# A change to a kernel

A Trainium2 kernel in Tile. Each change is traced through the code before it is run; then its result is given, and at the end why.

## The inputs

The reference program's inputs, by name, type and shape:

~~~text
L0_attn_x: float32 [4, 1024, 256]
L0_attn_wq: float32 [256, 256]
L0_attn_w_down: float32 [256, 128]
L0_attn_wk_up: float32 [128, 256]
L0_attn_wv_up: float32 [128, 256]
L0_attn_wo: float32 [256, 256]
L0_ffn_q_nw: float32 [255, 256]
L0_ffn_q_nb: float32 [255]
L0_ffn_q_w1: float32 [256, 256, 16]
L0_ffn_q_b1: float32 [256, 16]
L0_ffn_q_w2: float32 [256, 16, 256]
L0_ffn_q_b2: float32 [256, 256]
L0_ffn_k_nw: float32 [255, 256]
L0_ffn_k_nb: float32 [255]
L0_ffn_k_w1: float32 [256, 256, 16]
L0_ffn_k_b1: float32 [256, 16]
L0_ffn_k_w2: float32 [256, 16, 256]
L0_ffn_k_b2: float32 [256, 256]
L0_ffn_v_nw: float32 [255, 256]
L0_ffn_v_nb: float32 [255]
L0_ffn_v_w1: float32 [256, 256, 16]
L0_ffn_v_b1: float32 [256, 16]
L0_ffn_v_w2: float32 [256, 16, 256]
L0_ffn_v_b2: float32 [256, 256]
L0_ffn_f_nw: float32 [255, 256]
L0_ffn_f_nb: float32 [255]
L0_ffn_f_w1: float32 [256, 256, 16]
L0_ffn_f_b1: float32 [256, 16]
L0_ffn_f_w2: float32 [256, 16, 256]
L0_ffn_f_b2: float32 [256, 256]
~~~

## The kernel

This version passes the check below.

~~~python
import math
from contextlib import ExitStack
import numpy as np
import concourse.bacc as bacc
import concourse.bass as bass
import concourse.tile as tile
from concourse import mybir
from concourse._compat import with_exitstack
from concourse.bass_utils import run_bass_kernel_spmd
from concourse.bass_types import dram_disjoint_views
from concourse.masks import make_identity, make_upper_triangular
F32 = mybir.dt.float32
BF16 = mybir.dt.bfloat16
I32 = mybir.dt.int32
AF = mybir.ActivationFunctionType
ALU = mybir.AluOpType
AX = mybir.AxisListType
PSUM = bass.MemoryType.PSUM
DRAM = bass.MemoryType.DRAM
P = 128
B, T, E = 4, 1024, 256
NTOK = B * T
NT = NTOK // P
TPB = T // P
KC = E // P
DEPTH = 8
NODES = 2**DEPTH - 1
LEAVES = 2**DEPTH
LW = 16
EPB = P // LW
NBLK = LEAVES // EPB
BLK_LEVEL = 5
NGRP = (NTOK - NBLK) // P + NBLK
GCOL = 64
NSLOT = NGRP * P
FFFS = ("q", "k", "v", "f")
XW = E + len(FFFS)
WROW = E + KC * P + 1
H = 16
HD = E // H
HPAD = 32
LAT = E // 2
PAGE = 64
NEG = -1.0e30
C_JC, C_G, C_B, C_N2, C_EID, C_PID = 0, 32, 96, 128, 256, 257
C_COLS = 258
def bc(ap, axis, n):
    v = ap.unsqueeze(axis)
    shape = list(v.shape)
    shape[axis] = n
    return v.to_broadcast(shape)
@with_exitstack
def macaron_kernel(ctx: ExitStack, tc: tile.TileContext, a: dict, out: bass.AP):
    nc = tc.nc
    const = ctx.enter_context(tc.tile_pool(name="const", bufs=1))
    resid = ctx.enter_context(tc.tile_pool(name="resid", bufs=1))
    dram = ctx.enter_context(tc.tile_pool(name="dram", bufs=1, space=DRAM))
    pbig = ctx.enter_context(tc.tile_pool(name="pbig", bufs=3, space=PSUM))
    psm = ctx.enter_context(tc.tile_pool(name="psm", bufs=2, space=PSUM))
    n_big = [0]
    def big(shape):
        n_big[0] += 1
        return pbig.tile(shape, F32, tag="big", name=f"big{n_big[0]}")
    def sm(shape):
        n_big[0] += 1
        return psm.tile(shape, F32, tag="sm", name=f"sm{n_big[0]}")
    xres = resid.tile([P, NT, E], F32, name="xres")
    xn = resid.tile([P, NT, XW], F32, name="xn")
    ident = const.tile([P, P], F32, name="ident")
    make_identity(nc, ident)
    tri = const.tile([P, P], BF16, name="tri")
    make_upper_triangular(nc, tri, 1.0, diag=False)
    ones = const.tile([P, P], BF16, name="ones")
    nc.gpsimd.memset(ones, 1.0)
    cst = const.tile([P, C_COLS], F32, name="cst")
    nc.sync.dma_start(cst, a["cst"])
    blk_i = const.tile([P, NBLK], BF16, name="blk_i")
    nc.vector.tensor_copy(blk_i, cst[:, C_B : C_B + NBLK])
    node2 = const.tile([P, P], BF16, name="node2")
    nc.vector.tensor_copy(node2, cst[:, C_N2 : C_N2 + P])
    nwT = const.tile([P, KC, len(FFFS), NODES], F32, name="nwT")
    negnb = const.tile([P, len(FFFS), NODES], F32, name="negnb")
    with tc.tile_pool(name="nodes", bufs=2) as np_:
        nb = np_.tile([P, len(FFFS), NODES], F32, name="nb", bufs=1)
        for f, nm in enumerate(FFFS):
            nc.scalar.dma_start(nb[:, f, :], a[f"{nm}_nb"].partition_broadcast(P))
            pt = sm([P, KC, 2 * P])
            for r in range(2):
                n = min(P, NODES - r * P)
                nw = np_.tile([P, E], F32, name="nw")
                nc.sync.dma_start(nw[:n], a[f"{nm}_nw"][r * P : r * P + n, :])
                for c in range(KC):
                    nc.tensor.transpose(
                        pt[:, c, r * P : r * P + n], nw[:n, c * P : (c + 1) * P], ident[:n, :n]
                    )
            nc.vector.tensor_copy(nwT[:, :, f, :], pt[:, :, :NODES])
        nc.vector.tensor_scalar_mul(negnb, nb, -1.0)
    wcat = [dram.tile([NBLK * P, WROW], F32, name=f"wcat_{nm}") for nm in FFFS]
    xs, osrt = [], []
    for nm in FFFS[:3]:
        xs.append(dram.tile([NSLOT, XW], F32, name=f"xs_{nm}"))
        osrt.append(dram.tile([NSLOT, E], F32, name=f"os_{nm}"))
    xs.append(xs[0])
    osrt.append(osrt[0])
    zero = const.tile([P, XW], F32, name="zero")
    nc.vector.memset(zero, 0.0)
    for i in range(3):
        nc.scalar.dma_start(xs[i].rearrange("(g p) c -> p g c", p=P), bc(zero, 1, NGRP))
    def pack_weights(f, wp):
        nm = FFFS[f]
        nc.scalar.dma_start(wcat[f][:, :E], a[f"{nm}_w2"].rearrange("n l d -> (n l) d"))
        b1 = wp.tile([NBLK, P], F32, name=f"b1_{nm}", tag="b1")
        nc.sync.dma_start(b1, a[f"{nm}_b1"].rearrange("(b e) l -> b (e l)", e=EPB))
        pb = sm([P, NBLK])
        nc.tensor.transpose(pb, b1, ident[:NBLK, :NBLK])
        nb_half = P // EPB
        for hf in range(LEAVES // P):
            w1 = wp.tile([P, E, LW], F32, name=f"w1_{nm}{hf}", tag="w1")
            nc.sync.dma_start(w1, a[f"{nm}_w1"][hf * P : (hf + 1) * P])
            wt = wp.tile([P, nb_half, KC * P + 1], F32, name=f"wt_{nm}{hf}", tag="wt")
            nc.scalar.copy(
                wt[:, :, KC * P], pb[:, hf * nb_half : (hf + 1) * nb_half]
            )
            for c in range(KC):
                dst = wt[:, :, c * P : (c + 1) * P].rearrange("p b (e l) -> p l b e", l=LW)
                for l0 in range(0, LW, 4):
                    pw = sm([P, 4, P])
                    for l in range(4):
                        nc.tensor.transpose(pw[:, l, :], w1[:, c * P : (c + 1) * P, l0 + l], ident)
                    nc.scalar.copy(
                        dst[:, l0 : l0 + 4], pw.rearrange("p l (b e) -> p l b e", e=EPB)
                    )
            r0 = hf * nb_half * P
            nc.sync.dma_start(
                wcat[f][r0 : r0 + nb_half * P, E:].rearrange("(b p) c -> p b c", p=P), wt
            )
    def mean_var(pool, src, n, nm):
        mv = pool.tile([P, n, 2], F32, name=nm, tag=nm)
        for i in range(n):
            st = pool.tile([P, 6], F32, name=f"{nm}_st", tag="bn_st")
            nc.vector.bn_stats(st, src[:, i, :])
            nc.vector.bn_aggr(mv[:, i, :], st)
        return mv
    def layernorm(pool, dst, src, n):
        mv = mean_var(pool, src, n, "ln_mv")
        r = pool.tile([P, n], F32, name="ln_r", tag="ln_r")
        nc.vector.tensor_scalar_add(r, mv[:, :, 1], 1e-5)
        nc.scalar.activation(r, r, AF.Sqrt)
        nc.vector.reciprocal(r, r)
        for i in range(n):
            nc.vector.tensor_scalar(
                dst[:, i, :], src[:, i, :], mv[:, i, 0:1], r[:, i : i + 1], ALU.subtract, ALU.mult
            )
    def sd_norm(pool, dst, n):
        mv = mean_var(pool, dst, n, "sd_mv")
        r = pool.tile([P, n], F32, name="sd_r", tag="sd_r")
        nc.scalar.activation(r, mv[:, :, 1], AF.Sqrt, scale=E / (E - 1.0))
        nc.vector.tensor_scalar_add(r, r, 1e-5)
        nc.scalar.activation(r, r, AF.Sqrt)
        nc.vector.reciprocal(r, r)
        for i in range(n):
            nc.vector.tensor_scalar(
                dst[:, i, :], dst[:, i, :], mv[:, i, 0:1], r[:, i : i + 1], ALU.subtract, ALU.mult
            )
    def transposed(pool, src, nm, bufs=None):
        pt = sm([P, KC, P])
        for c in range(KC):
            nc.tensor.transpose(pt[:, c, :], src[:, c * P : (c + 1) * P], ident)
        dst = pool.tile([P, KC, P], F32, name=nm, tag=nm, bufs=bufs)
        nc.scalar.copy(dst, pt)
        return dst
    TB = 4
    def decide(pool, bits, i, t, f0, nf):
        xT = transposed(pool, xn[:, t, :], "xT")
        pl = big([P, 2, 512])
        for half in range((nf + 1) // 2):
            f, n = f0 + 2 * half, min(2, nf - 2 * half)
            for c in range(KC):
                nc.tensor.matmul(
                    pl[:, half, : n * NODES],
                    xT[:, c, :],
                    nwT[:, c, f : f + n, :],
                    start=(c == 0),
                    stop=(c == KC - 1),
                )
            nc.vector.tensor_tensor(
                bits[:, i, 2 * half : 2 * half + n, :],
                pl[:, half, : n * NODES].rearrange("p (f n) -> p f n", n=NODES),
                negnb[:, f : f + n, :],
                ALU.is_gt,
            )
    def follow(pool, bits, t, f0, nf, oh, leaf):
        n = TB * nf
        bt = bits.rearrange("p t f n -> p (t f) n")
        heap = pool.tile([P, n, 2 * P], BF16, name="heap", tag="heap")
        nc.vector.tensor_copy(heap[:, :, 3], bt[:, :, 0])
        nc.vector.tensor_scalar(heap[:, :, 2], bt[:, :, 0], -1.0, 1.0, ALU.mult, ALU.add)
        for d in range(1, DEPTH - 1):
            w = 2**d
            child = heap[:, :, 2 * w : 4 * w].rearrange("p n (w s) -> p n w s", s=2)
            par = heap[:, :, w : 2 * w]
            nc.vector.tensor_tensor(child[:, :, :, 1], par, bt[:, :, w - 1 : 2 * w - 1], ALU.mult)
            nc.vector.tensor_tensor(child[:, :, :, 0], par, child[:, :, :, 1], ALU.subtract)
        last = pool.tile([P, n, P], BF16, name="last", tag="last")
        nc.vector.tensor_tensor(last, bt[:, :, P - 1 : 2 * P - 1], bc(node2, 1, n), ALU.add)
        nc.vector.tensor_tensor(last, last, heap[:, :, P : 2 * P], ALU.mult)
        lf = pool.tile([P, n], F32, name="lf", tag="lf")
        nc.vector.tensor_reduce(lf, last, AX.X, ALU.add)
        hot = heap[:, :, NBLK : 2 * NBLK]
        nc.vector.tensor_copy(
            oh[:, t : t + TB].rearrange("p t f b -> p (t f) b"), hot
        )
        num = pool.tile([P, n, NBLK], BF16, name="num", tag="num")
        nc.vector.tensor_tensor(num, hot, bc(blk_i, 1, n), ALU.mult)
        blk = pool.tile([P, n], F32, name="blk", tag="blk")
        nc.vector.tensor_reduce(blk, num, AX.X, ALU.add)
        nc.vector.tensor_copy(leaf[:, t : t + TB, :], lf.rearrange("p (t f) -> p t f", f=nf))
        nc.vector.scalar_tensor_tensor(
            xn[:, t : t + TB, E + f0 : E + f0 + nf],
            blk.rearrange("p (t f) -> p t f", f=nf),
            -float(EPB),
            lf.rearrange("p (t f) -> p t f", f=nf),
            ALU.mult,
            ALU.add,
        )
    def place(pool, nf, oh, slot, gidx):
        acc = pool.tile([P, NT + 1, nf, NBLK], BF16, name="acc")
        nc.vector.memset(acc[:, 0], 0.0)
        for t in range(NT):
            nc.vector.tensor_tensor(acc[:, t + 1], acc[:, t], oh[:, t], ALU.add)
        pc = sm([P, nf, NBLK])
        nc.tensor.matmul(pc, ones, acc[:, NT], start=True, stop=True)
        cnt = pool.tile([P, nf, NBLK], F32, name="cnt")
        nc.vector.tensor_copy(cnt, pc)
        for f in range(nf):
            m1 = pool.tile([P, NBLK, NT], BF16, name="m1", tag="m1")
            nc.vector.tensor_tensor(
                m1, bc(cnt[:, f, :], 2, NT), bc(cst[:, C_JC : C_JC + NT], 1, NBLK), ALU.is_gt
            )
            ng = pool.tile([P, NBLK], F32, name="ng", tag="ng")
            nc.vector.tensor_reduce(ng, m1, AX.X, ALU.add)
            gend = pool.tile([P, NBLK], F32, name="gend", tag="gend")
            onesf = cst[:, C_B + 1 : C_B + 2].to_broadcast([P, NBLK])
            nc.vector.tensor_tensor_scan(gend, onesf, ng, 0.0, ALU.mult, ALU.add)
            first = pool.tile([P, NBLK], F32, name="first", tag="first")
            nc.vector.tensor_sub(first, gend, ng)
            nc.vector.tensor_scalar_mul(first, first, float(P))
            m2 = pool.tile([P, GCOL, NBLK], BF16, name="m2", tag="m2")
            nc.vector.tensor_tensor(
                m2, bc(cst[:, C_G : C_G + GCOL], 2, NBLK), bc(gend, 1, GCOL), ALU.is_ge
            )
            gb = pool.tile([P, GCOL], F32, name="gb", tag="gb")
            nc.vector.tensor_reduce(gb, m2, AX.X, ALU.add)
            nc.vector.tensor_scalar(gb, gb, float(NBLK - 1), float(P), ALU.min, ALU.mult)
            nc.vector.tensor_scalar(
                gidx[:, f, :], gb, cst[:, C_PID : C_PID + 1], None, ALU.add
            )
            pr = big([P, 2, NT // 2, NBLK])
            for h in range(2):
                ts_ = slice(h * NT // 2, (h + 1) * NT // 2)
                nc.tensor.matmul(pr[:, h], tri, oh[:, ts_, f, :], start=True, stop=False)
                nc.tensor.matmul(pr[:, h], ones, acc[:, ts_, f, :], start=False, stop=True)
            row = pool.tile([P, NT, NBLK], F32, name="row", tag="row")
            nc.vector.tensor_tensor(
                row, pr.rearrange("p h t b -> p (h t) b"), bc(first, 1, NT), ALU.add
            )
            nc.vector.tensor_tensor(row, row, oh[:, :, f, :], ALU.mult)
            sf = pool.tile([P, NT], F32, name="sf", tag="sf")
            nc.vector.tensor_reduce(sf, row, AX.X, ALU.add)
            nc.vector.tensor_copy(slot[:, f, :], sf)
    def scatter(fs, slot):
        views = {f: dram_disjoint_views(xs[f], NT) for f in fs}
        for t in range(NT):
            for i, f in enumerate(fs):
                nc.gpsimd.indirect_dma_start(
                    out=views[f][t],
                    out_offset=bass.IndirectOffsetOnAxis(ap=slot[:, i, t : t + 1], axis=0),
                    in_=xn[:, t, :],
                    in_offset=None,
                )
    def leaves(pool, f, gidx, func):
        def load(g):
            xg = pool.tile([P, XW], F32, name="xg", tag="xg", bufs=4)
            nc.sync.dma_start(xg, xs[f][g * P : (g + 1) * P, :])
            wg = pool.tile([P, WROW], F32, name="wg", tag="wg", bufs=6)
            nc.gpsimd.indirect_dma_start(
                out=wg,
                out_offset=None,
                in_=wcat[f],
                in_offset=bass.IndirectOffsetOnAxis(ap=gidx[:, g : g + 1], axis=0),
            )
            pa = big([P, 2, 4, P])
            for c in range(KC):
                nc.tensor.transpose(pa[:, 0, c, :], xg[:, c * P : (c + 1) * P], ident)
            nc.tensor.transpose(
                pa[:, 0, KC, :], xg[:, E + f : E + f + 1].to_broadcast([P, P]), ident
            )
            xT = pool.tile([P, KC + 1, P], F32, name="xgT", tag="xgT", bufs=3)
            nc.vector.tensor_copy(xT, pa[:, 0, : KC + 1, :])
            return wg, pa, xT
        def hidden(wg, pa, xT):
            ph = pa[:, 1, 0, :]
            for c in range(KC):
                nc.tensor.matmul(
                    ph,
                    wg[:, E + c * P : E + (c + 1) * P],
                    xT[:, c, :],
                    start=(c == 0),
                    stop=(c == KC - 1),
                )
            hid = pool.tile([P, P], F32, name="hid", tag="hid", bufs=3)
            nc.scalar.activation(hid, ph, func, bias=wg[:, WROW - 1 : WROW])
            nc.vector.scalar_tensor_tensor(
                hid, xT[:, KC, :], cst[:, C_EID : C_EID + 1], hid, ALU.is_equal, ALU.mult
            )
            return wg, hid
        def result(g, wg, hid):
            po = sm([P, E])
            nc.tensor.matmul(po, hid, wg[:, :E], start=True, stop=True)
            og = pool.tile([P, E], F32, name="og", tag="og", bufs=4)
            nc.scalar.copy(og, po)
            nc.sync.dma_start(osrt[f][g * P : (g + 1) * P, :], og)
        loaded, hid = {}, {}
        for g in range(NGRP + 2):
            if g < NGRP:
                loaded[g] = load(g)
            if 0 <= g - 1 < NGRP:
                hid[g - 1] = hidden(*loaded.pop(g - 1))
            if g >= 2:
                result(g - 2, *hid.pop(g - 2))
    def fetch(pool, f, i, t, slot, leaf, nm, bufs=3):
        y = pool.tile([P, E], F32, name=f"y_{nm}", tag=f"y_{nm}", bufs=bufs)
        nc.gpsimd.indirect_dma_start(
            out=y,
            out_offset=None,
            in_=osrt[f],
            in_offset=bass.IndirectOffsetOnAxis(ap=slot[:, i, t : t + 1], axis=0),
        )
        b2 = pool.tile([P, E], F32, name=f"b2_{nm}", tag=f"b2_{nm}", bufs=bufs)
        nc.gpsimd.indirect_dma_start(
            out=b2,
            out_offset=None,
            in_=a[f"{FFFS[f]}_b2"],
            in_offset=bass.IndirectOffsetOnAxis(ap=leaf[:, t, i : i + 1], axis=0),
        )
        return y, b2
    def score(pool, qT, kT, i):
        ps = big([P, T])
        for n0 in range(0, T, 512):
            for c in range(KC):
                nc.tensor.matmul(
                    ps[:, n0 : n0 + 512],
                    qT[:, c, i * P : (i + 1) * P],
                    kT[:, c, n0 : n0 + 512],
                    start=(c == 0),
                    stop=(c == KC - 1),
                )
        mx = pool.tile([P, 1], F32, name="mx", tag="mx")
        nc.vector.tensor_reduce(mx, ps, AX.X, ALU.max)
        nc.vector.tensor_scalar_mul(mx, mx, -1.0 / math.sqrt(E))
        pr = pool.tile([P, T], F32, name="pr", tag="pr")
        rs = pool.tile([P, 1], F32, name="rs", tag="rs")
        nc.scalar.activation(pr, ps, AF.Exp, bias=mx, scale=1.0 / math.sqrt(E), accum_out=rs)
        nc.vector.reciprocal(rs, rs)
        return pr, rs
    def weigh(pool, vb, t, pr, rs):
        pt = big([P, TPB, P])
        for j in range(TPB):
            nc.tensor.transpose(pt[:, j, :], pr[:, j * P : (j + 1) * P], ident)
        pT = pool.tile([P, TPB, P], F32, name="pT", tag="pT")
        hb = TPB // 2
        nc.vector.tensor_copy(pT[:, :hb], pt[:, :hb])
        nc.scalar.copy(pT[:, hb:], pt[:, hb:])
        po = sm([P, E])
        for j in range(TPB):
            nc.tensor.matmul(po, pT[:, j, :], vb[:, j, :], start=(j == 0), stop=(j == TPB - 1))
        nc.vector.scalar_tensor_tensor(
            xn[:, t, :E], po, rs, xn[:, t, :E], ALU.mult, ALU.add
        )
    def ffn(first: bool, last: bool):
        fs = (0, 1, 2)
        with ExitStack() as es:
            idx = es.enter_context(tc.tile_pool(name="idx", bufs=1))
            slot = idx.tile([P, 3, NT], I32, name="slot")
            leaf = idx.tile([P, NT, 3], I32, name="leaf")
            gidx = idx.tile([P, 3, GCOL], I32, name="gidx")
            slot_f = idx.tile([P, 1, NT], I32, name="slot_f")
            leaf_f = idx.tile([P, NT, 1], I32, name="leaf_f")
            gidx_f = idx.tile([P, 1, GCOL], I32, name="gidx_f")
            oh_f = idx.tile([P, NT, 1, NBLK], BF16, name="oh_f")
            with tc.tile_pool(name="route", bufs=1) as rp:
                oh = rp.tile([P, NT, 3, NBLK], BF16, name="oh")
                with tc.tile_pool(name="head", bufs=2) as hp, ExitStack() as ws:
                    if first:
                        wp = ws.enter_context(tc.tile_pool(name="pack", bufs=2))
                        for f in range(len(FFFS)):
                            pack_weights(f, wp)
                        nc.vector.memset(xn[:, :, E:], 0.0)
                    for t in range(0, NT, TB):
                        if first:
                            for i in range(t, t + TB):
                                nc.sync.dma_start(
                                    xres[:, i, :],
                                    a["x"][i // TPB, (i % TPB) * P : (i % TPB + 1) * P, :],
                                )
                        layernorm(hp, xn[:, t : t + TB, :E], xres[:, t : t + TB, :], TB)
                        sd_norm(hp, xn[:, t : t + TB, :E], TB)
                        bits = hp.tile([P, TB, 3, NODES], BF16, name="bits", tag="bits")
                        for i in range(TB):
                            decide(hp, bits, i, t + i, 0, 3)
                        follow(hp, bits, t, 0, 3, oh, leaf)
                place(rp, 3, oh, slot, gidx)
            scatter(fs, slot)
            with tc.tile_pool(name="leaves", bufs=2) as lp:
                for f in fs:
                    leaves(lp, f, gidx[:, f, :], AF.Relu)
            with tc.tile_pool(name="attn", bufs=2) as ap:
                for b in range(B):
                    qT = ap.tile([P, KC, T], F32, name="qT", tag="qT")
                    kT = ap.tile([P, KC, T], F32, name="kT", tag="kT")
                    vb = ap.tile([P, TPB, E], F32, name="vb", tag="vb")
                    for i in range(TPB):
                        t = b * TPB + i
                        for f, dst in ((0, qT), (1, kT)):
                            y, b2 = fetch(ap, f, f, t, slot, leaf, FFFS[f])
                            nc.vector.tensor_add(y, y, b2)
                            pt = sm([P, KC, P])
                            for c in range(KC):
                                nc.tensor.transpose(pt[:, c, :], y[:, c * P : (c + 1) * P], ident)
                            nc.scalar.copy(dst[:, :, i * P : (i + 1) * P], pt)
                        y, b2 = fetch(ap, 2, 2, t, slot, leaf, "v")
                        nc.vector.tensor_add(vb[:, i, :], y, b2)
                    pr = None
                    for i in range(TPB + 1):
                        ahead = score(ap, qT, kT, i) if i < TPB else None
                        if pr:
                            weigh(ap, vb, b * TPB + i - 1, *pr)
                            if (i - 1) % TB == 0:
                                bits = ap.tile([P, TB, 1, NODES], BF16, name="bits_f", tag="bits_f")
                            decide(ap, bits, (i - 1) % TB, b * TPB + i - 1, 3, 1)
                            if i % TB == 0:
                                follow(ap, bits, b * TPB + i - TB, 3, 1, oh_f, leaf_f)
                        pr = ahead
            with tc.tile_pool(name="route_f", bufs=1) as rp:
                place(rp, 1, oh_f, slot_f, gidx_f)
            scatter((3,), slot_f)
            with tc.tile_pool(name="leaves_f", bufs=2) as lp:
                leaves(lp, 3, gidx_f[:, 0, :], AF.Gelu)
            with tc.tile_pool(name="end", bufs=2) as ep:
                for t in range(NT):
                    y, b2 = fetch(ep, 3, 0, t, slot_f, leaf_f, "f", bufs=4)
                    nc.vector.tensor_add(y, y, b2)
                    nc.vector.tensor_add(y, y, xn[:, t, :E])
                    nc.vector.scalar_tensor_tensor(
                        xres[:, t, :], y, 0.5, xres[:, t, :], ALU.mult, ALU.add
                    )
                    if last:
                        nc.sync.dma_start(
                            out[t // TPB, (t % TPB) * P : (t % TPB + 1) * P, :], xres[:, t, :]
                        )
    def attention():
        with ExitStack() as es:
            wp = es.enter_context(tc.tile_pool(name="aw", bufs=1))
            ap = es.enter_context(tc.tile_pool(name="mla", bufs=2))
            wq = wp.tile([P, KC, E], F32, name="wq_sb")
            nc.sync.dma_start(wq, a["wq"].rearrange("(c p) n -> p c n", p=P))
            wd = wp.tile([P, KC, LAT], F32, name="wd_sb")
            nc.sync.dma_start(wd, a["w_down"].rearrange("(c p) n -> p c n", p=P))
            wkv = wp.tile([P, 2, E], F32, name="wkv_sb")
            nc.sync.dma_start(wkv[:, 0, :], a["wk_up"])
            nc.sync.dma_start(wkv[:, 1, :], a["wv_up"])
            wo = wp.tile([P, KC, E], F32, name="wo_sb")
            nc.sync.dma_start(wo, a["wo"].rearrange("(c p) n -> p c n", p=P))
            rope = wp.tile([P, TPB, 2, HD], F32, name="rope_sb")
            nc.sync.dma_start(rope, a["rope"])
            kpad = wp.tile([P, H, HPAD], F32, name="kpad")
            qpad = wp.tile([P, H, HPAD], F32, name="qpad")
            for pad in (kpad, qpad):
                nc.vector.memset(pad, 0.0)
            nc.vector.memset(kpad[PAGE:, :, HD : HD + 1], 1.0)
            nc.vector.memset(qpad[:PAGE, :, HD : HD + 1], NEG)
            def rotate(dst, src, i):
                s2 = src.rearrange("p h (w s) -> p h w s", s=2)
                tmp = ap.tile([P, H, HD], F32, name="rtmp", tag="rtmp")
                t2 = tmp.rearrange("p h (w s) -> p h w s", s=2)
                sn = rope[:, i, 1, :].rearrange("p (w s) -> p w s", s=2)
                nc.vector.tensor_tensor(dst[:, :, :HD], src, bc(rope[:, i, 0, :], 1, H), ALU.mult)
                for s in range(2):
                    nc.vector.tensor_tensor(
                        t2[:, :, :, s], s2[:, :, :, 1 - s], bc(sn[:, :, s], 1, H), ALU.mult
                    )
                nc.vector.tensor_add(dst[:, :, :HD], dst[:, :, :HD], tmp)
            def by_heads(dst, src):
                pt = sm([P, H // 4, P])
                for hg in range(H // 4):
                    nc.tensor.transpose(
                        pt[:, hg, :],
                        src[:, 4 * hg : 4 * hg + 4, :].rearrange("p h d -> p (h d)"),
                        ident,
                    )
                nc.scalar.copy(dst, pt)
            def score(unit, qT, kT, tiles):
                i, heads = unit
                h0, w = heads[0], (i + 1) * P
                if h0 == 0:
                    mx = ap.tile([P, H], F32, name="mxh", tag="mxh")
                    rs = ap.tile([P, H], F32, name="rsh", tag="rsh")
                    tiles[i] = mx, rs
                mx, rs = tiles[i]
                ps = big([P, 2, 512])
                pf = ps.rearrange("p u n -> p (u n)")
                for h in heads:
                    hg, r = divmod(h, 4)
                    r *= HPAD
                    cuts = [*range(0, i * P, 512), i * P]
                    for n0, n1 in zip(cuts, [*cuts[1:], w]):
                        kk = r + HD + (1 if n0 == i * P else 0)
                        o = (h - h0) * 512 + n0
                        nc.tensor.matmul(
                            pf[:, o : o + n1 - n0],
                            qT[r:kk, hg, i * P : (i + 1) * P],
                            kT[r:kk, hg, n0:n1],
                            start=True,
                            stop=True,
                        )
                m = mx[:, h0 : h0 + len(heads)]
                nc.vector.tensor_reduce(
                    m, ps[:, :, :w] if len(heads) == 2 else pf[:, :w], AX.X, ALU.max
                )
                nc.vector.tensor_scalar_mul(m, m, -1.0 / math.sqrt(HD))
                weights = {}
                for h in heads:
                    pr = ap.tile([P, T], F32, name="prh", tag="prh", bufs=4)
                    o = (h - h0) * 512
                    nc.scalar.activation(
                        pr[:, :w],
                        pf[:, o : o + w],
                        AF.Exp,
                        bias=mx[:, h : h + 1],
                        scale=1.0 / math.sqrt(HD),
                        accum_out=rs[:, h : h + 1],
                    )
                    weights[i, h] = pr
                return weights
            def flip(i, h, pr):
                pt = big([P, TPB, P])
                for j in range(i + 1):
                    nc.tensor.transpose(pt[:, j, :], pr[:, j * P : (j + 1) * P], ident)
                pT = ap.tile([P, TPB, P], F32, name="pTh", tag="pTh", bufs=3)
                if h % 2:
                    nc.scalar.copy(pT[:, : i + 1], pt[:, : i + 1])
                else:
                    nc.vector.tensor_copy(pT[:, : i + 1], pt[:, : i + 1])
                return pT
            def weigh(i, h, pT, v, b, tiles):
                if h == 0:
                    tiles["po"] = sm([P, H, HD])
                po = tiles["po"]
                for j in range(i + 1):
                    nc.tensor.matmul(
                        po[:, h, :],
                        pT[:, j, :],
                        v[:, j, h * HD : (h + 1) * HD],
                        start=(j == 0),
                        stop=(j == i),
                    )
                if h < H - 1:
                    return
                t, rs = b * TPB + i, tiles[i][1]
                nc.vector.reciprocal(rs, rs)
                o = ap.tile([P, H, HD], F32, name="o", tag="o")
                nc.vector.tensor_tensor(o, po, bc(rs, 2, HD), ALU.mult)
                oT = transposed(ap, o.rearrange("p h d -> p (h d)"), "oT")
                px = sm([P, E])
                for c in range(KC):
                    nc.tensor.matmul(
                        px, oT[:, c, :], wo[:, c, :], start=(c == 0), stop=(c == KC - 1)
                    )
                nc.vector.tensor_add(xres[:, t, :], px, xres[:, t, :])
            for b in range(B):
                qT = ap.tile([P, H // 4, T], F32, name="qTh", tag="qTh", bufs=1)
                kT = ap.tile([P, H // 4, T], F32, name="kTh", tag="kTh", bufs=1)
                v = ap.tile([P, TPB, E], F32, name="vh", tag="vh")
                z = xn[:, b * TPB : (b + 1) * TPB, :E]
                layernorm(ap, z, xres[:, b * TPB : (b + 1) * TPB, :], TPB)
                for i in range(TPB):
                    zT = transposed(ap, z[:, i, :], "zT")
                    pl = sm([LAT, P])
                    for c in range(KC):
                        nc.tensor.matmul(
                            pl, wd[:, c, :], zT[:, c, :], start=(c == 0), stop=(c == KC - 1)
                        )
                    lat = ap.tile([LAT, P], F32, name="lat", tag="lat")
                    nc.vector.tensor_copy(lat, pl)
                    pq = sm([P, H, HD])
                    for c in range(KC):
                        nc.tensor.matmul(
                            pq, zT[:, c, :], wq[:, c, :], start=(c == 0), stop=(c == KC - 1)
                        )
                    rotate(qpad, pq, i)
                    by_heads(qT[:, :, i * P : (i + 1) * P], qpad)
                    pk = sm([P, 2, H, HD])
                    nc.tensor.matmul(pk, lat, wkv, start=True, stop=True)
                    rotate(kpad, pk[:, 0], i)
                    nc.scalar.copy(v[:, i, :], pk[:, 1].rearrange("p h d -> p (h d)"))
                    by_heads(kT[:, :, i * P : (i + 1) * P], kpad)
                units = [
                    (i, range(h, h + nh))
                    for i in range(TPB)
                    for nh in ((2,) if (i + 1) * P <= 512 else (1,))
                    for h in range(0, H, nh)
                ]
                tiles = {}
                waiting, last_head = None, None
                for unit in [*units, None]:
                    weights = score(unit, qT, kT, tiles) if unit else {}
                    for i, h in waiting or ():
                        pT = flip(i, h, waiting[i, h])
                        if last_head:
                            weigh(*last_head, v, b, tiles)
                        last_head = (i, h, pT)
                    waiting = weights
                weigh(*last_head, v, b, tiles)
    ffn(first=True, last=False)
    attention()
    ffn(first=False, last=True)
def _constants():
    p = np.arange(P, dtype=np.float32)[:, None]
    cst = np.zeros((P, C_COLS), np.float32)
    cst[:, C_JC : C_JC + NT] = np.arange(NT) * P
    cst[:, C_G : C_G + GCOL] = np.arange(GCOL)
    cst[:, C_B : C_B + NBLK] = np.arange(NBLK)
    cst[:, C_N2 : C_N2 + P] = np.arange(P) * 2
    cst[:, C_EID : C_EID + 1] = p // LW
    cst[:, C_PID : C_PID + 1] = p
    inv = 1.0 / 10000.0 ** (np.arange(0, HD, 2, dtype=np.float32) / HD)
    ang = np.outer(np.arange(T, dtype=np.float32), inv)
    cos, sin = np.cos(ang).astype(np.float32), np.sin(ang).astype(np.float32)
    tab = np.stack([np.repeat(cos, 2, 1), np.stack([-sin, sin], -1).reshape(T, HD)], 1)
    rope = np.ascontiguousarray(tab.reshape(TPB, P, 2, HD).transpose(1, 0, 2, 3))
    return {"cst": cst, "rope": rope}
_NAMES = {f"L0_attn_{n}": n for n in ("x", "wq", "w_down", "wk_up", "wv_up", "wo")}
_NAMES |= {
    f"L0_ffn_{f}_{n}": f"{f}_{n}" for f in FFFS for n in ("nw", "nb", "w1", "b1", "w2", "b2")
}
def kernel(**inputs):
    nc = bacc.Bacc("TRN2", target_bir_lowering=False, num_devices=1)
    arrays = {short: np.ascontiguousarray(inputs[name]) for name, short in _NAMES.items()}
    arrays |= _constants()
    aps = {
        n: nc.dram_tensor(f"in_{n}", v.shape, mybir.dt.from_np(v.dtype), kind="ExternalInput").ap()
        for n, v in arrays.items()
    }
    out = nc.dram_tensor("out_0", (B, T, E), F32, kind="ExternalOutput").ap()
    with tile.TileContext(nc) as tc:
        macaron_kernel(tc, aps, out)
    r = run_bass_kernel_spmd(nc, [{f"in_{n}": v for n, v in arrays.items()}], core_ids=[0])
    return r.results[0]["out_0"]
~~~

## The check

Each version is built for the chip and then run in the instruction-level simulator with its race detector on. The run must end, and the outputs must be finite and agree with the reference within bounds. A version can fail by a data race, a semaphore race, a deadlock, NaN or inf, wrong values, a read of memory that it has not written, or a refusal by the build. The simulator fills memory that was never written with NaN and refuses most reads of bytes that still belong to an earlier tile. Tile gives a tile its slot at its first write; tiles of one tag take their slots in the order in which the code first writes them, while other ready work may be reordered; a deadlock over slots is found when the kernel is built. The race detector takes semaphore waits and drains, with what follows from them, as order. Queue order serves between TensorE's matmuls and transposes, except in the row-tile case below; on another engine it does not order a compute instruction's write after an earlier compute instruction's read, whatever the distance. It also counts as data races, when nothing orders them, two engines on one PSUM bank and 32-partition quadrant, reads included; two matmuls from different row tiles of one tiling mode into one bank and quadrant; and two Pool instructions in which different Q7 cores both read or both write the same 16 partitions, the cores being counted from each operand's start partition. A wait on an engine's compute instruction covers its earlier compute instructions. Most reads of SBUF or PSUM bytes last written under another tensor's name are refused, padding included.

## Change 1, to the kernel above

~~~diff
--- before.py
+++ after.py
@@ -65,7 +65,7 @@
         n_big[0] += 1
         return psm.tile(shape, F32, tag="sm", name=f"sm{n_big[0]}")
     xres = resid.tile([P, NT, E], F32, name="xres")
-    xn = resid.tile([P, NT, XW], F32, name="xn")
+    xn = None
     ident = const.tile([P, P], F32, name="ident")
     make_identity(nc, ident)
     tri = const.tile([P, P], BF16, name="tri")
@@ -378,8 +378,11 @@
             xn[:, t, :E], po, rs, xn[:, t, :E], ALU.mult, ALU.add
         )
     def ffn(first: bool, last: bool):
+        nonlocal xn
         fs = (0, 1, 2)
         with ExitStack() as es:
+            xnp = es.enter_context(tc.tile_pool(name="xnp", bufs=1))
+            xn = xnp.tile([P, NT, XW], F32, name="xn")
             idx = es.enter_context(tc.tile_pool(name="idx", bufs=1))
             slot = idx.tile([P, 3, NT], I32, name="slot")
             leaf = idx.tile([P, NT, 3], I32, name="leaf")
@@ -459,6 +462,9 @@
                             out[t // TPB, (t % TPB) * P : (t % TPB + 1) * P, :], xres[:, t, :]
                         )
     def attention():
+        QB = 4
+        QN = QB * P
+        MROW, PROW = HD, HD + 1
         with ExitStack() as es:
             wp = es.enter_context(tc.tile_pool(name="aw", bufs=1))
             ap = es.enter_context(tc.tile_pool(name="mla", bufs=2))
@@ -475,10 +481,18 @@
             nc.sync.dma_start(rope, a["rope"])
             kpad = wp.tile([P, H, HPAD], F32, name="kpad")
             qpad = wp.tile([P, H, HPAD], F32, name="qpad")
-            for pad in (kpad, qpad):
+            mpad = wp.tile([P, H, HPAD], F32, name="mpad")
+            for pad in (kpad, qpad, mpad):
                 nc.vector.memset(pad, 0.0)
-            nc.vector.memset(kpad[PAGE:, :, HD : HD + 1], 1.0)
-            nc.vector.memset(qpad[:PAGE, :, HD : HD + 1], NEG)
+            nc.vector.memset(kpad[:, :, MROW : MROW + 1], 1.0)
+            nc.vector.memset(kpad[PAGE:, :, PROW : PROW + 1], 1.0)
+            nc.vector.memset(qpad[:PAGE, :, PROW : PROW + 1], NEG)
+            vpads = []
+            for n in range(2):
+                v = wp.tile([P, TPB, H, HPAD], F32, name=f"vpad{n}")
+                nc.gpsimd.memset(v, 0.0)
+                nc.gpsimd.memset(v[:, :, :, HD : HD + 1], 1.0)
+                vpads.append(v)
             def rotate(dst, src, i):
                 s2 = src.rearrange("p h (w s) -> p h w s", s=2)
                 tmp = ap.tile([P, H, HD], F32, name="rtmp", tag="rtmp")
@@ -489,8 +503,8 @@
                     nc.vector.tensor_tensor(
                         t2[:, :, :, s], s2[:, :, :, 1 - s], bc(sn[:, :, s], 1, H), ALU.mult
                     )
-                nc.vector.tensor_add(dst[:, :, :HD], dst[:, :, :HD], tmp)
-            def by_heads(dst, src):
+                nc.gpsimd.tensor_add(dst[:, :, :HD], dst[:, :, :HD], tmp)
+            def heads_out(src):
                 pt = sm([P, H // 4, P])
                 for hg in range(H // 4):
                     nc.tensor.transpose(
@@ -498,129 +512,180 @@
                         src[:, 4 * hg : 4 * hg + 4, :].rearrange("p h d -> p (h d)"),
                         ident,
                     )
-                nc.scalar.copy(dst, pt)
-            def score(unit, qT, kT, tiles):
-                i, heads = unit
-                h0, w = heads[0], (i + 1) * P
-                if h0 == 0:
-                    mx = ap.tile([P, H], F32, name="mxh", tag="mxh")
-                    rs = ap.tile([P, H], F32, name="rsh", tag="rsh")
-                    tiles[i] = mx, rs
-                mx, rs = tiles[i]
+                return pt
+            qTs, kTs = {}, {}
+            def prepare(b, i):
+                v = vpads[b % 2]
+                if i == 0:
+                    qTs[b] = ap.tile([P, H // 4, T], F32, name="qTh", tag="qTh")
+                    kTs[b] = ap.tile([P, H // 4, T], F32, name="kTh", tag="kTh")
+                z = ap.tile([P, 1, E], F32, name="z", tag="z")
+                layernorm(ap, z, xres[:, b * TPB + i : b * TPB + i + 1, :], 1)
+                zT = transposed(ap, z[:, 0, :], "zT")
+                pl = sm([LAT, P])
+                for c in range(KC):
+                    nc.tensor.matmul(
+                        pl, wd[:, c, :], zT[:, c, :], start=(c == 0), stop=(c == KC - 1)
+                    )
+                lat = ap.tile([LAT, P], F32, name="lat", tag="lat")
+                nc.scalar.copy(lat, pl)
+                pq = sm([P, H, HD])
+                for c in range(KC):
+                    nc.tensor.matmul(
+                        pq, zT[:, c, :], wq[:, c, :], start=(c == 0), stop=(c == KC - 1)
+                    )
+                rotate(qpad, pq, i)
+                nc.scalar.copy(qTs[b][:, :, i * P : (i + 1) * P], heads_out(qpad))
+                pk = sm([P, 2, H, HD])
+                nc.tensor.matmul(pk, lat, wkv, start=True, stop=True)
+                rotate(kpad, pk[:, 0], i)
+                nc.scalar.copy(v[:, i, :, :HD], pk[:, 1])
+                nc.scalar.copy(kTs[b][:, :, i * P : (i + 1) * P], heads_out(kpad))
+            mxs = {}
+            def largest(b, i, hg):
+                qT, kT, w = qTs[b], kTs[b], (i + 1) * P
+                if hg == 0:
+                    mxs[b, i] = ap.tile([P, H], F32, name="mxh", tag="mxh")
+                mx = mxs[b, i]
+                nh = 2 if w <= 512 else 1
+                cuts = [*range(0, i * P, 512), i * P]
+                for half in range(0, 4, 2 * nh):
+                    ps = [big([P, 2, 512]) for _ in range(2)]
+                    for n0, n1 in zip(cuts, [*cuts[1:], w]):
+                        for u in range(2 * nh):
+                            r = HPAD * (half + u)
+                            kk = r + (PROW + 1 if n0 == i * P else HD)
+                            o = (u % nh) * 512 + n0
+                            nc.tensor.matmul(
+                                ps[u // nh].rearrange("p u n -> p (u n)")[:, o : o + n1 - n0],
+                                qT[r:kk, hg, i * P : (i + 1) * P],
+                                kT[r:kk, hg, n0:n1],
+                                start=True,
+                                stop=True,
+                            )
+                    for k in range(2):
+                        h = 4 * hg + half + k * nh
+                        nc.vector.tensor_reduce(
+                            mx[:, h : h + nh],
+                            ps[k][:, :, :w]
+                            if nh == 2
+                            else ps[k].rearrange("p u n -> p (u n)")[:, :w],
+                            AX.X,
+                            ALU.max,
+                        )
+            def guard(b, i):
+                nc.gpsimd.tensor_scalar_mul(
+                    mpad[:, :, MROW], mxs.pop((b, i)), -1.0
+                )
+                q = qTs[b][:, :, i * P : (i + 1) * P]
+                nc.vector.tensor_tensor(q, heads_out(mpad), q, ALU.add)
+            def weights(b, qb, hg, j, pair, pTs):
+                qT, kT = qTs[b], kTs[b]
+                off = max(0, (j - QB * qb) * P)
                 ps = big([P, 2, 512])
-                pf = ps.rearrange("p u n -> p (u n)")
-                for h in heads:
-                    hg, r = divmod(h, 4)
-                    r *= HPAD
-                    cuts = [*range(0, i * P, 512), i * P]
-                    for n0, n1 in zip(cuts, [*cuts[1:], w]):
-                        kk = r + HD + (1 if n0 == i * P else 0)
-                        o = (h - h0) * 512 + n0
+                cuts = [(off, off + P), (off + P, QN)] if j >= QB * qb else [(0, QN)]
+                for n, (n0, n1) in enumerate(cuts):
+                    if n0 == n1:
+                        continue
+                    for u in range(2):
+                        r = HPAD * (2 * pair + u)
+                        kk = r + (PROW + 1 if n == 0 and j >= QB * qb else MROW + 1)
                         nc.tensor.matmul(
-                            pf[:, o : o + n1 - n0],
-                            qT[r:kk, hg, i * P : (i + 1) * P],
-                            kT[r:kk, hg, n0:n1],
+                            ps[:, u, n0:n1],
+                            kT[r:kk, hg, j * P : (j + 1) * P],
+                            qT[r:kk, hg, qb * QN + n0 : qb * QN + n1],
                             start=True,
                             stop=True,
                         )
-                m = mx[:, h0 : h0 + len(heads)]
-                nc.vector.tensor_reduce(
-                    m, ps[:, :, :w] if len(heads) == 2 else pf[:, :w], AX.X, ALU.max
+                pT = ap.tile([P, 2, QN], F32, name="pTh", tag="pTh", bufs=6)
+                nc.scalar.activation(
+                    pT[:, :, off:], ps[:, :, off:], AF.Exp, scale=1.0 / math.sqrt(HD)
                 )
-                nc.vector.tensor_scalar_mul(m, m, -1.0 / math.sqrt(HD))
-                weights = {}
-                for h in heads:
-                    pr = ap.tile([P, T], F32, name="prh", tag="prh", bufs=4)
-                    o = (h - h0) * 512
-                    nc.scalar.activation(
-                        pr[:, :w],
-                        pf[:, o : o + w],
-                        AF.Exp,
-                        bias=mx[:, h : h + 1],
-                        scale=1.0 / math.sqrt(HD),
-                        accum_out=rs[:, h : h + 1],
-                    )
-                    weights[i, h] = pr
-                return weights
-            def flip(i, h, pr):
-                pt = big([P, TPB, P])
-                for j in range(i + 1):
-                    nc.tensor.transpose(pt[:, j, :], pr[:, j * P : (j + 1) * P], ident)
-                pT = ap.tile([P, TPB, P], F32, name="pTh", tag="pTh", bufs=3)
-                if h % 2:
-                    nc.scalar.copy(pT[:, : i + 1], pt[:, : i + 1])
-                else:
-                    nc.vector.tensor_copy(pT[:, : i + 1], pt[:, : i + 1])
-                return pT
-            def weigh(i, h, pT, v, b, tiles):
-                if h == 0:
-                    tiles["po"] = sm([P, H, HD])
-                po = tiles["po"]
-                for j in range(i + 1):
-                    nc.tensor.matmul(
-                        po[:, h, :],
-                        pT[:, j, :],
-                        v[:, j, h * HD : (h + 1) * HD],
-                        start=(j == 0),
-                        stop=(j == i),
-                    )
-                if h < H - 1:
-                    return
-                t, rs = b * TPB + i, tiles[i][1]
-                nc.vector.reciprocal(rs, rs)
+                pTs[j, pair] = pT
+            def weigh(b, qb, hg, j, pTs, acc):
+                off = max(0, (j - QB * qb) * P)
+                for pair in range(2):
+                    pT = pTs.pop((j, pair))
+                    for u in range(2):
+                        r = HPAD * (2 * pair + u)
+                        nc.tensor.matmul(
+                            acc[r : r + HPAD, off:],
+                            vpads[b % 2][:, j, 4 * hg + 2 * pair + u, :],
+                            pT[:, u, off:],
+                            start=(j == 0),
+                            stop=(j == QB * qb + QB - 1),
+                        )
+            def finish(b, i, ou, n):
+                pt = sm([P, H, HPAD])
+                for hg in range(H // 4):
+                    nc.tensor.transpose(
+                        pt[:, 4 * hg : 4 * hg + 4, :].rearrange("p h d -> p (h d)"),
+                        ou[:, hg, n * P : (n + 1) * P],
+                        ident,
+                    )
+                rs = ap.tile([P, H], F32, name="rsh", tag="rsh")
+                nc.vector.reciprocal(rs, pt[:, :, HD])
                 o = ap.tile([P, H, HD], F32, name="o", tag="o")
-                nc.vector.tensor_tensor(o, po, bc(rs, 2, HD), ALU.mult)
+                nc.vector.tensor_tensor(o, pt[:, :, :HD], bc(rs, 2, HD), ALU.mult)
+                yield 1.5
                 oT = transposed(ap, o.rearrange("p h d -> p (h d)"), "oT")
+                yield 0.5
                 px = sm([P, E])
                 for c in range(KC):
                     nc.tensor.matmul(
                         px, oT[:, c, :], wo[:, c, :], start=(c == 0), stop=(c == KC - 1)
                     )
+                t = b * TPB + i
                 nc.vector.tensor_add(xres[:, t, :], px, xres[:, t, :])
-            for b in range(B):
-                qT = ap.tile([P, H // 4, T], F32, name="qTh", tag="qTh", bufs=1)
-                kT = ap.tile([P, H // 4, T], F32, name="kTh", tag="kTh", bufs=1)
-                v = ap.tile([P, TPB, E], F32, name="vh", tag="vh")
-                z = xn[:, b * TPB : (b + 1) * TPB, :E]
-                layernorm(ap, z, xres[:, b * TPB : (b + 1) * TPB, :], TPB)
-                for i in range(TPB):
-                    zT = transposed(ap, z[:, i, :], "zT")
-                    pl = sm([LAT, P])
-                    for c in range(KC):
-                        nc.tensor.matmul(
-                            pl, wd[:, c, :], zT[:, c, :], start=(c == 0), stop=(c == KC - 1)
-                        )
-                    lat = ap.tile([LAT, P], F32, name="lat", tag="lat")
-                    nc.vector.tensor_copy(lat, pl)
-                    pq = sm([P, H, HD])
-                    for c in range(KC):
-                        nc.tensor.matmul(
-                            pq, zT[:, c, :], wq[:, c, :], start=(c == 0), stop=(c == KC - 1)
-                        )
-                    rotate(qpad, pq, i)
-                    by_heads(qT[:, :, i * P : (i + 1) * P], qpad)
-                    pk = sm([P, 2, H, HD])
-                    nc.tensor.matmul(pk, lat, wkv, start=True, stop=True)
-                    rotate(kpad, pk[:, 0], i)
-                    nc.scalar.copy(v[:, i, :], pk[:, 1].rearrange("p h d -> p (h d)"))
-                    by_heads(kT[:, :, i * P : (i + 1) * P], kpad)
-                units = [
-                    (i, range(h, h + nh))
-                    for i in range(TPB)
-                    for nh in ((2,) if (i + 1) * P <= 512 else (1,))
-                    for h in range(0, H, nh)
-                ]
-                tiles = {}
-                waiting, last_head = None, None
-                for unit in [*units, None]:
-                    weights = score(unit, qT, kT, tiles) if unit else {}
-                    for i, h in waiting or ():
-                        pT = flip(i, h, waiting[i, h])
-                        if last_head:
-                            weigh(*last_head, v, b, tiles)
-                        last_head = (i, h, pT)
-                    waiting = weights
-                weigh(*last_head, v, b, tiles)
+            done = set()
+            def scores_stream():
+                for b in range(B):
+                    for qb in range(TPB // QB):
+                        for i in range(QB * qb, QB * qb + QB):
+                            prepare(b, i)
+                            yield b, 3.0
+                            for hg in range(H // 4):
+                                largest(b, i, hg)
+                                yield b, 4 * ((i + 1) * P / 960.0 + 0.1)
+                            guard(b, i)
+                        done.add((b, qb))
+                        yield b, 0.7
+            def weights_stream():
+                tail = iter(())
+                for b in range(B):
+                    for qb in range(TPB // QB):
+                        yield (b, qb), 0.0
+                        ou = ap.tile([P, H // 4, QN], F32, name="ou", tag="ou", bufs=1)
+                        for hg in range(H // 4):
+                            acc = sm([P, QN])
+                            pTs = {}
+                            last = QB * qb + QB - 1
+                            for j in range(last + 2):
+                                if j <= last:
+                                    off = max(0, (j - QB * qb) * P)
+                                    for pair in range(2):
+                                        weights(b, qb, hg, j, pair, pTs)
+                                        yield (b, qb), 2 * (QN - off) / 1200.0 + 0.25
+                                if j:
+                                    weigh(b, qb, hg, j - 1, pTs, acc)
+                                next(tail, None)
+                            nc.scalar.copy(ou[:, hg, :], acc)
+                        for n in range(QB):
+                            for cost in finish(b, QB * qb + n, ou, n):
+                                yield (b, qb), cost
+            ss, ws = scores_stream(), weights_stream()
+            ts = tw = 0.0
+            s_now, w_now = next(ss, None), next(ws, None)
+            at = {}
+            while s_now or w_now:
+                ready = w_now and w_now[0] in done
+                held = s_now and w_now and s_now[0] > w_now[0][0] + 1
+                if ready and (not s_now or held or tw <= ts):
+                    tw = max(tw, at.setdefault(w_now[0], ts)) + w_now[1]
+                    w_now = next(ws, None)
+                else:
+                    ts += s_now[1]
+                    s_now = next(ss, None)
     ffn(first=True, last=False)
     attention()
     ffn(first=False, last=True)
~~~

### Trace

1. The hunks, in order.
- Hunks 1 and 2: `xn` leaves `resid` and becomes a tile of the pool `xnp`, one per `ffn` call.
- Hunk 3: `QB = 4`, `QN = 512`, `MROW = 16`, `PROW = 17`.
- Hunk 4: a new `mpad`; `kpad` column 16 is 1 on all partitions; the page mask moves to column 17; two `vpad` tiles [128, 8, 16, 32] are set by Pool, column 16 to 1.
- Hunk 5: the last add of `rotate` moves to Pool; `heads_out` returns the `sm` tile.
- Hunk 6: `prepare`, `largest`, `guard`, `weights`, `weigh` and `finish` are rewritten. `qTh` and `kTh` take 2 slots, `pTh` 6, `ou` 1. `acc` is an `sm` tile. Two generators are interleaved.

2. Does the second `ffn` read `xn` bytes that were not written under the new tile? Before the change, one tile lived through both calls. Now `xn = xnp.tile(...)` is fresh in each call. The clearing line is unchanged: `nc.vector.memset(xn[:, :, E:], 0.0)` sits under `if first:`.
- Second call, `first=False`: `layernorm` writes `xn[:, t : t + TB, :E]`, columns 0-255.
- `follow(hp, bits, t, 0, 3, oh, leaf)` writes `E + f0 : E + f0 + nf`, columns 256-258.
- `scatter(fs, slot)` reads `in_=xn[:, t, :]`, all XW = 260 columns.
- Column 259 is written only by `follow(..., 3, 1, oh_f, leaf_f)`, later, in the `attn` pool.

So at t = 0 of the second call's first scatter, column 259 is unwritten under this tile. Its bytes were last held by the first `xn` tile or by an attention tile, if the address range was used before; otherwise they were never written. The check refuses such a read. This is certain on every schedule, provided the build and attention get that far.

3. Space in attention, per partition. With `xn` gone, `xres` takes 32 KiB and the constants about 19 KiB (`nwT` 8160 B, `negnb` 4080 B, small ones).
- `aw`: weights 7 KiB, `rope` 1, three pads 6, `vpad` 2 × 16, total 46 KiB.
- `mla`: `qTh` 2 × 16, `kTh` 2 × 16, `pTh` 6 × 4, `ou` 8, and `rtmp`, `z`, `zT`, `lat`, `o`, `oT` about 11, total about 107 KiB.

The sum is about 204 KiB against about 208, so bytes are needed.
- Constants: `ident` 512, `tri` 256, `ones` 256, `cst` 1032, `blk_i` 64, `node2` 256, `nwT` 8160, `negnb` 4080, `zero` 1040 = 15656. This corrects the 19 KiB above.
- `xres` 32768; `aw` 47104.
- `mla`: 65536 + 24576 + 8192 + five 1 KiB tags × 2 = 10240 + `lat` 1024 + small tags about 600 = 110168.

The total is 205696 against about 212,800, about 7 KiB spare before small padding. In `ffn`, `xn` is live as before, so that peak is the same. PSUM keeps 3 × 2 + 2 × 1 = 8 banks: `acc` [128, 512] and `pt` [128, 16, 32] are 2048 B each.

4. Can the two `sm` slots deadlock while `acc` is held? `acc = sm([P, QN])` is first written by `weigh(..., j - 1, ...)` at j = 1 and released after `nc.scalar.copy(ou[:, hg, :], acc)`. Meanwhile the scores stream has one slot.
- In `prepare`: the transpose tile is copied to `zT`; `pl` is copied to `lat`; `pq` is read by `rotate`'s Vector ops, before `heads_out(qpad)` needs a slot.
- `pk` is read by `rotate(kpad, ...)` and `nc.scalar.copy(v[:, i, :, :HD], pk[:, 1])`, both written before `heads_out(kpad)`.
- In `finish`, `pt` is consumed before `yield 1.5`, and `oT`'s tile before `yield 0.5`.

Each tile's readers precede the next allocation in code, so one free slot suffices.

5. Other tags. In `largest`, two `big` tiles of three are written and reduced before the yield. In `weights`, `ps` is read by the Exp before its yield. `pTh` holds j and j − 1, four tiles of six. `mxh` is popped by `guard` for each i. `ou` is read fully by `finish` before the next block. All of these fit.

6. How far ahead may the scores stream run? `held` is `s_now[0] > w_now[0][0] + 1`, but a generator emits its code before it yields. After the item `(1, 0.7)` is consumed, `next(ss)` emits `prepare(2, 0)`. That writes a third `qTh` tile and `vpads[0]`, which is safe only if batch 0's weights are fully emitted.
- Scores cost: per block, 12 + 0.7 plus 16 × (w/960 + 0.1) summed. That gives 12.7 + 27.7 = 40.4 for qb 0 and 12.7 + 61.9 = 74.6 for qb 1, so 115 a batch.
- Weights cost: qb 0 gives 4 × (2 × 2.13 + 2) + 8 = 33; qb 1 gives 4 × (6.27 + 8.83) + 8 = 68.4.
- Block (0, 0) runs from 40 to 73, block (0, 1) from 115 to 183. `prepare(2, 0)` comes at ts = 230.
- Batch 1 ends near 298 and `prepare(3, 0)` comes at 345.

The weights stream finishes in time in both cases, so no third live tile arises.

7. Do row tiles share a bank? In `largest` with nh = 2, u = 0..3 has r = 0, 32, 64, 96 and goes to tile `u // 2`, offset `(u % 2) * 512`: four banks. With nh = 1, each u has its own tile. In `weights`, `ps[:, u, ...]` gives each row tile its own bank. A reused slot waits on the Vector or Scalar reader. In `weigh`, K = 128 and the outputs start at partitions 0, 32, 64, 96. The Trainium skill, PSUM — Partial Sum Buffer, states that groups in different quadrants of one bank are independent, and `start=(j == 0)` has off = 0, covering all 512 columns.

8. Values and engines.
- Rows `r : r + 17` add `-max` times the ones of `kpad`; the diagonal block uses 18 rows, which adds NEG for query < 64 and key ≥ 64, as in `largest`.
- `qT` row 16 is zero until `guard`.
- `pT[:, u, off:]` is read exactly where it was written.
- Column 16 of `vpad` gives a sum of at least about 1.
- The Pool ops touch only SBUF, all from partition 0.
- Vector and Scalar both read `pk`, as a same-bank pair within one tile that Tile serializes.
- `guard` has one PSUM input.

Nothing fails here.

9. Weighing. Space fits by step 3, the slots do not cycle by steps 4 to 6, and attention reads only what it wrote. The first `ffn` is covered by the memset. The first certain fault is step 2: the second `ffn`'s scatter reads column 259 of a new `xn` tile that no instruction has written yet. The forecast is a refused read of unwritten or foreign bytes; a build refusal over space or slots is the smaller remaining risk.

Verdict before the run: it reads memory that it has not written, or goes out of bounds (chance of passing: 4 in 100).

### Result

The version read memory that it had not written, or went out of bounds.

~~~text
RuntimeError: Attempt to read data for sbuf tensor xn_18302 (id: 2796) accessed memory that's potentially conflicting with
  - wq_sb_10831 (line 471, id: 2002)
~~~

## Trying a fix

Step 2 found this fault. The refused `xn_18302` is the second call's `xn`, placed over bytes that `wq_sb_10831` held in attention. Column 259 needs a write in each call before `scatter`; the existing `memset`, taken out of `if first:`, supplies it.

~~~diff
--- before.py
+++ after.py
@@ -399,5 +399,5 @@
                         for f in range(len(FFFS)):
                             pack_weights(f, wp)
-                        nc.vector.memset(xn[:, :, E:], 0.0)
+                    nc.vector.memset(xn[:, :, E:], 0.0)
                     for t in range(0, NT, TB):
                         if first:
~~~

Both calls now clear columns 256 to 259 of their own `xn` before `follow` writes 256 to 258, and `layernorm` writes the rest, so `scatter` reads only written bytes. No tile or space is added. Column 259 holds 0 until the last `follow` sets it, and the q, k and v leaves do not read it. The remaining risk is wrong values in the new attention that the refusal hid; steps 4 to 8 find none. Chance of passing: 88 in 100.

The patched version passed the check.

The run confirms that the second call now passes the check, races and values included; the patched version was not run on a chip. The patch cures the fault and gives up no part of the change. The forecast's "the q, k and v leaves do not read it" is false: `nc.sync.dma_start(xg, xs[f][g * P : (g + 1) * P, :])` loads column 259, but nothing computes on it. Clearing only column `E + 3` would also do.

## Why change 1 failed

The rule that decides is the check's own: most reads of bytes last written under another tensor's name are refused. The message names no instruction, but the patch that passed adds a write to columns 256 to 259 of `xn` alone, and `scatter` is the only code that reads those columns; `transposed` reads only `KC * P` = 256 columns. In the original kernel one `resid` tile lived through both calls, and that protected these lines.

By the code only the checker objects (chip not run). The stale column lands in column 259 of `xs`, but `leaves` for f = 0-2 computes only on columns 0-255 and `E + f`. For f = 3, every row that `fetch` reads back has been rewritten by `scatter((3,), slot_f)`.

The trace in hindsight. The forecast before the first run was right. Step 2 decided it, and the message confirms its case of an attention tile as the last owner of the bytes.

The failing run had already passed the build and reached the second `ffn`, which settles the space and slot doubts of steps 3 to 6. The patched version passed the whole check, so no race or wrong value lay hidden in the new attention, as steps 7 and 8 expected.

To carry over. When a long-lived tile becomes one allocated per call, list every column that its widest read touches (here a whole-row DMA), and check that each of them is written in every new tile before that read. A column that only a one-time initialisation under a guard such as `if first:` wrote needs a write in each call.
